# A change to a kernel

A Trainium2 kernel in Tile. Each change is traced through the code before it is run; then its result is given, and at the end why.

## The inputs

The reference program's inputs, by name, type and shape:

~~~text
L0_attn_x: float32 [8, 1024, 256]
L0_attn_Wq: float32 [16, 256, 64]
L0_attn_Wk: float32 [16, 256, 64]
L0_attn_Wv: float32 [16, 256, 64]
L0_attn_Wp: float32 [1024, 256]
L0_attn_bp: float32 [256]
L0_attn_rel_table: float32 [33, 16]
L0_ffn_W_r: float32 [256, 256]
L0_ffn_W_k: float32 [256, 256]
L0_ffn_W_v: float32 [256, 256]
L0_ffn_mu_r: float32 [256]
L0_ffn_mu_k: float32 [256]
~~~

## The kernel

This version passes the check below. Parts that the changes do not touch are left out, as marked.

~~~python
from contextlib import ExitStack
import concourse.bass as bass
import concourse.tile as tile
from concourse import mybir
from concourse.masks import make_identity
from concourse._compat import with_exitstack
F32 = mybir.dt.float32
AF = mybir.ActivationFunctionType
ALU = mybir.AluOpType
AX = mybir.AxisListType
PSUM = bass.MemoryType.PSUM
EPS = 1e-5
MAX_REL = 16
MASKED = -1e30
STEPS = ((7, 1), (6, 0), (5, 3), (4, 2))
HOP = 0.25
LANDING = 2.5
SWITCH = 0.2
ISSUE = 0.66
RECORD = {512: 0.24, 384: 0.195, 256: 0.145, 128: 0.092}
class Buf:
    def __init__(self, ring, name):
        self.ring, self.name = ring, name
        self.maker, self.tile, self.writers, self.users = None, None, [], []
        self.old = ring.owners[-ring.n] if len(ring.owners) >= ring.n else None
        self.before = ring.owners[-1] if ring.owners else None
        ring.owners.append(self)
class Ring:
    def __init__(self, pool, shape, tag, n):
        self.pool, self.shape, self.tag, self.n, self.owners = pool, shape, tag, n, []
    def __call__(self, name):
        return Buf(self, name)
class Task:
    def __init__(self, eng, cost, fn, prio, mode, banks):
        self.eng, self.cost, self.fn, self.prio, self.mode = eng, cost, fn, prio, mode
        self.banks, self.held, self.readers = banks, [], [0] * banks
        self.deps, self.makes, self.frees = [], [], []
        self.users, self.left, self.ready, self.end = [], 0, 0.0, None
class Planner:
    def __init__(self, banks, between):
        self.between = between
        self.tasks = []
        self.ready = {e: [] for e in ("pe", "sp", "act", "dve", "pool")}
        self.free = dict.fromkeys(self.ready, 0.0)
        self.mode, self.gate = None, None
        self.bank_free = dict.fromkeys(range(banks), 0.0)
    def add(self, eng, cost, fn, *deps, w=(), r=(), prio=0.0, mode="full", banks=0, frees=None):
        t = Task(eng, cost, fn, prio, mode, banks)
        t.deps = list(deps)
        if self.gate is not None:
            t.deps.append(self.gate)
        for b in r:
            b, part = b if isinstance(b, tuple) else (b, None)
            t.deps += [d for p, d in b.writers if part is None or p == part]
            b.users.append(t)
        for b in w:
            b, part = b if isinstance(b, tuple) else (b, None)
            if b.maker is None:
                b.maker = t
                t.makes.append(b)
                if b.old is not None:
                    t.deps.append(b.old.users)
                if b.before is not None:
                    t.deps.append(b.before.maker)
            elif b.maker is not t:
                t.deps.append(b.maker)
            if frees is not None and b.old is not None:
                frees[0].deps.append(b.old.users)
            if frees is not None and b.maker is not t and (frees[0], 0) not in b.maker.frees:
                frees[0].deps.append(b.maker)
            b.writers.append((part, t))
            b.users.append(t)
        if frees is not None:
            t.deps.append(frees[0])
            t.frees.append(frees)
            frees[0].readers[frees[1]] += 1
        self.tasks.append(t)
        return t
# ... lines 79 to 100 left out
    def run(self):
        new, self.tasks = self.tasks, []
        for t in new:
            deps = set()
            for d in t.deps:
                deps.update(d if isinstance(d, list) else [d])
            for d in deps - {t}:
                if d.end is None:
                    d.users.append(t)
                    t.left += 1
                else:
                    t.ready = max(t.ready, self.seen(d, t))
        for t in new:
            if not t.left:
                self.ready[t.eng].append(t)
        for _ in new:
            picks = list(filter(None, map(self.pick, self.ready)))
            if not picks:
                self.between(min(self.bank_free, key=self.bank_free.get))
                self.mode = "full"
                picks = list(filter(None, map(self.pick, self.ready)))
            start, t = min(picks, key=lambda g: g[0])
            self.ready[t.eng].remove(t)
            if t.eng == "pe":
                start += SWITCH * self.switch(t)
                self.mode = t.mode
            t.held = sorted(self.bank_free, key=self.bank_free.get)[: t.banks]
            for i in t.held:
                del self.bank_free[i]
            for b in t.makes:
                b.tile = b.ring.pool.tile(
                    b.ring.shape, F32, tag=b.ring.tag, name=b.name, bufs=b.ring.n
                )
            t.fn()
            t.end = self.free[t.eng] = start + t.cost
            for d, i in t.frees:
                d.readers[i] -= 1
                if not d.readers[i]:
                    self.bank_free[d.held[i]] = t.end + HOP
            for u in t.users:
                u.ready = max(u.ready, self.seen(t, u))
                u.left -= 1
                if not u.left:
                    self.ready[u.eng].append(u)
# ... lines 145 to 161 left out
):
    nc = tc.nc
    B, T, C = x.shape
    H, _, D = Wq.shape
    P = 128
    NT = T // P
    NC = C // P
    NPAIR = H // 2
    NCP = NT // 2
    CT = 2 * P
    HB = 512
    BW = P + MAX_REL
    WL = P - 1 + BW
    QD = 32
    NQ = P // QD
    QSCALE = D**-0.5
    NS = len(STEPS)
    assert (NT, NC) == (8, 2)
    const = ctx.enter_context(tc.tile_pool(name="const", bufs=1))
    ctx.enter_context(tc.manual_schedule())
    ident = const.tile([P, P], F32, name="ident")
    make_identity(nc, ident)
    wp_sb = const.tile([P, NPAIR, C], F32, name="wp_sb")
    wrT = const.tile([P, NC, C], F32, name="wrT")
    wkT = const.tile([P, NC, C], F32, name="wkT")
    wvT = const.tile([P, NC, C], F32, name="wvT")
    bp_bc = const.tile([P, C], F32, name="bp_bc")
    mu = const.tile([P, 2, NC], F32, name="mu")
    onem = const.tile([P, 2, NC], F32, name="onem")
    bm = const.tile([P, H, BW], F32, name="bm")
    mhalf = const.tile([P, 2], F32, name="mhalf")
    nc.gpsimd.memset(mhalf, -0.5)
    dram = ctx.enter_context(tc.tile_pool(name="dram", bufs=1, space=bass.MemoryType.DRAM))
    ps_l = ctx.enter_context(tc.tile_pool(name="ps_l", bufs=1, space=PSUM))
    ps_m = ctx.enter_context(tc.tile_pool(name="ps_m", bufs=1, space=PSUM))
    small = ctx.enter_context(tc.tile_pool(name="small", bufs=4))
    ins = ctx.enter_context(tc.tile_pool(name="ins", bufs=1))
    acts = ctx.enter_context(tc.tile_pool(name="acts", bufs=1))
    bank = [ps_m.tile([P, HB], F32, name=f"pm{i}") for i in range(4)]
# ... lines 201 to 204 left out
    add = plan.add
    def pm(t, i=0):
        return bank[t.held[i]]
    def halves(t, i=0):
        return pm(t, i).rearrange("p (k f) -> p k f", k=2)
    rows2 = [P, 2, C]
    R = {
        "xin": Ring(ins, rows2, "xin", 1),
        "xre": Ring(ins, rows2, "xre", 1),
        "wq": Ring(ins, [P, NC, P], "wq", 1),
        "wk": Ring(ins, [P, NC, P], "wk", 1),
        "wv": Ring(ins, [P, 2, NC, D], "wv", 1),
        "xn": Ring(acts, rows2, "xn", 1),
        "yn": Ring(acts, rows2, "yn", 1),
        "ao": Ring(acts, rows2, "ao", 1),
        "f": Ring(acts, rows2, "f", 1),
        "xkr": Ring(acts, [P, NC, CT], "xkr", 1),
        "xr": Ring(acts, [P, NC, CT], "xr", 1),
        "ynT": Ring(acts, [P, NC, CT + 1], "ynT", 1),
        "q": Ring(acts, [P, T], "q", 2),
        "k": Ring(acts, [P, T], "k", 2),
        "v": Ring(acts, [P, NT, P], "v", 2),
        "sl": Ring(ps_l, [P, 2, T], "sl", 1),
        "pl": Ring(acts, [P, T], "pl", 3),
        "ph": Ring(acts, [P, HB], "ph", 4),
        "carry": Ring(small, [P, NC], "carry", 2),
    }
    for n in ("ve", "nm", "rs", "nb"):
        R[n] = Ring(small, [P, 2], n, 4)
    for n in ("nmax", "rcp"):
        R[n] = Ring(small, [P, 2], n, 6)
    R["tot"] = Ring(small, [P, 2], "tot", 6)
    for c in range(NCP):
        R["oT", c] = Ring(acts, [P, CT], f"oT{c}", NPAIR)
        R["y", c] = Ring(acts, rows2, f"y{c}", 1)
    for g in range(2):
        R["xnT", g] = Ring(acts, [P, NC, HB], f"xnT{g}", 2)
    def rows_of(t, b, c):
        return t[b, c * CT : (c + 1) * CT, :].rearrange("(n p) c -> p n c", p=P)
    def load_rows(buf, b, c, prio):
        add(
            "sp",
            ISSUE,
            lambda: nc.sync.dma_start(buf.tile, rows_of(x, b, c)),
            w=[buf],
            prio=prio,
        )
    weights = {}
    def load_wqk(u, prio):
        pr = units[u][1]
        for name, w in (("q", Wq), ("k", Wk)):
            buf = weights[u, name] = R["w" + name](f"w{name}_{u}")
            def go(buf=buf, w=w):
                for cc in range(NC):
                    nc.sync.dma_start(
                        buf.tile[:, cc, :].rearrange("p (h d) -> p h d", d=D),
                        w[2 * pr : 2 * pr + 2, cc * P : (cc + 1) * P, :].rearrange(
                            "h p d -> p h d"
                        ),
                    )
            add("sp", 2 * ISSUE, go, w=[buf], prio=prio)
    def load_wv(u, prio):
        pr = units[u][1]
        buf = weights[u, "v"] = R["wv"](f"wv_{u}")
        def go():
            nc.sync.dma_start(
                buf.tile.rearrange("p h c d -> p (h c) d"),
                Wv[2 * pr : 2 * pr + 2].rearrange("h (c p) d -> p (h c) d", p=P),
            )
        add("sp", ISSUE, go, w=[buf], prio=prio)
    def norm_stats(src, what, prio):
        ve, nm = R["ve"](f"ve_{what}"), R["nm"](f"nm_{what}")
        def go():
            st = small.tile([P, 2, 6], F32, tag="st", name=f"st_{what}")
            mv = small.tile([P, 2, 2], F32, tag="mv", name=f"mv_{what}")
            for i in range(2):
                nc.vector.bn_stats(st[:, i, :], src.tile[:, i, :])
            for i in range(2):
                nc.vector.bn_aggr(mv[:, i, :], st[:, i, :])
            nc.vector.tensor_scalar(ve.tile, mv[:, :, 1], EPS, None, ALU.add)
            nc.vector.tensor_scalar(nm.tile, mv[:, :, 0], -1.0, None, ALU.mult)
        add("dve", 1.4, go, r=[src], w=[ve, nm], prio=prio + 0.5)
        return ve, nm
    def normed(dst, src, rn, what, prio):
        ve, nm = rn
        rs, nb = R["rs"](f"rs_{what}"), R["nb"](f"nb_{what}")
        def power():
            nc.gpsimd.tensor_tensor(rs.tile, ve.tile, mhalf, ALU.pow)
            nc.gpsimd.tensor_tensor(nb.tile, nm.tile, rs.tile, ALU.mult)
        add("pool", 1.0, power, r=[ve, nm], w=[rs, nb], prio=prio + 0.3)
        def go():
            for i in range(2):
                nc.gpsimd.tensor_scalar(
                    dst.tile[:, i, :],
                    src.tile[:, i, :],
                    rs.tile[:, i : i + 1],
                    nb.tile[:, i : i + 1],
                    ALU.mult,
                    ALU.add,
                )
        return add("pool", 1.1, go, r=[src, rs, nb], w=[dst], prio=prio + 0.3)
    def plus(dst, other, prio):
        def go():
            nc.gpsimd.tensor_tensor(dst.tile, dst.tile, other.tile, ALU.add)
        add("pool", 1.3, go, r=[dst, other], w=[dst], prio=prio + 0.3)
    def turned(dst, view, src, prio, part=None):
        def go():
            for k in range(2):
                for cc in range(NC):
                    nc.tensor.transpose(
                        halves(t)[:, cc, k * P : (k + 1) * P],
                        src.tile[:, k, cc * P : (cc + 1) * P],
                        ident,
                    )
# ... lines 319 to 326 left out
        )
    def stages_in(b, c, first=False):
        box = {}
        def s0(prio):
            box["x"] = (R["y", c] if first else R["xin"])(f"xin_{b}_{c}")
            load_rows(box["x"], b, c, prio)
        def s1(prio):
            box["rn"] = norm_stats(box["x"], f"in_{b}_{c}", prio)
        def s2(prio):
            box["xn"] = R["xn"](f"xn_{b}_{c}")
            normed(box["xn"], box["x"], box["rn"], f"in_{b}_{c}", prio)
        def s3(prio):
            g, i = divmod(c, 2)
            if i == 0:
                xnT[b, g] = R["xnT", g](f"xnT_{b}_{g}")
            turned(xnT[b, g], lambda t: t[:, :, i * CT : (i + 1) * CT], box["xn"], prio)
        return [s0, s1, s2, s3]
    def stages_out(b, c):
        box = {}
        def mm(k, prio):
            def go():
                for pr in range(NPAIR):
                    nc.tensor.matmul(
                        pm(t)[:, :C],
                        oT[b, pr, c].tile[:, k * P : (k + 1) * P],
                        wp_sb[:, pr, :],
                        start=(pr == 0),
                        stop=(pr == NPAIR - 1),
                    )
            t = add(
                "pe",
                3.6,
                go,
                wp_done,
                r=[oT[b, pr, c] for pr in range(NPAIR)],
                prio=prio + 0.5,
                banks=1,
            )
            add(
                "dve",
                0.35,
                lambda: nc.vector.tensor_tensor(
                    box["ao"].tile[:, k, :], pm(t)[:, :C], bp_bc, ALU.add
                ),
                w=[box["ao"]],
                frees=(t, 0),
                prio=prio - 0.3,
            )
        def s0(prio):
            box["ao"] = R["ao"](f"ao_{b}_{c}")
            mm(0, prio)
        def s1(prio):
            mm(1, prio)
            box["rn"] = norm_stats(box["ao"], f"ao_{b}_{c}", prio)
            box["x"] = R["xre"](f"xre_{b}_{c}")
            load_rows(box["x"], b, c, prio)
        def s2(prio):
            ys[b, c] = R["y", c](f"y_{b}_{c}")
            normed(ys[b, c], box["ao"], box["rn"], f"ao_{b}_{c}", prio)
            plus(ys[b, c], box["x"], prio)
        return [s0, s1, s2]
    def stages_ffn(b, c):
        box = {}
        def s0(prio):
            box["rn"] = norm_stats(ys[b, c], f"y_{b}_{c}", prio)
        def s1(prio):
            box["yn"] = R["yn"](f"yn_{b}_{c}")
            normed(box["yn"], ys[b, c], box["rn"], f"y_{b}_{c}", prio)
        def s2(prio):
            ynT = box["ynT"] = R["ynT"](f"ynT_{b}_{c}")
            if c == 0:
# ... lines 398 to 409 left out
            if c + 1 < NCP:
                new = carry[b, c] = R["carry"](f"carry_{b}_{c}")
                add(
                    "pool",
                    0.15,
                    lambda: nc.gpsimd.tensor_copy(new.tile, ynT.tile[:, :, CT]),
                    r=[ynT],
                    w=[new],
                    prio=prio,
                )
        def s3(prio):
            for w, name, tag in ((1, "xk", "xkr"), (0, "xr", "xr")):
                buf = box[name] = R[tag](f"{name}_{b}_{c}")
                def go(w=w, buf=buf):
                    for cc in range(NC):
                        nc.scalar.mul(
                            buf.tile[:, cc, :],
                            box["ynT"].tile[:, cc, 0:CT],
                            onem[:, w, cc : cc + 1],
                        )
                add("act", 0.6, go, r=[box["ynT"]], w=[buf], prio=prio + 0.5)
        def s4(prio):
            for w, name in ((1, "xk"), (0, "xr")):
                buf = box[name]
                def go(w=w, buf=buf):
                    for cc in range(NC):
                        nc.vector.scalar_tensor_tensor(
                            buf.tile[:, cc, :],
                            box["ynT"].tile[:, cc, 1 : CT + 1],
                            mu[:, w, cc : cc + 1],
                            buf.tile[:, cc, :],
                            ALU.mult,
                            ALU.add,
                        )
                add("dve", 0.8, go, r=[box["ynT"], buf], w=[buf], prio=prio + 0.5)
        def s5(prio):
            def go():
                for kk in range(NC):
                    for cc in range(NC):
                        nc.tensor.matmul(
                            halves(t)[:, kk, :],
                            wkT[:, cc, kk * P : (kk + 1) * P],
                            box["xk"].tile[:, cc, :],
                            start=(cc == 0),
                            stop=(cc == NC - 1),
                        )
            t = add("pe", 1.85, go, r=[box["xk"]], prio=prio + 0.5, banks=1)
            ka = box["ka"] = R["ynT"](f"ka_{b}_{c}")
            add(
                "act",
                0.5,
                lambda: nc.scalar.activation(ka.tile[:, :, :CT], halves(t), AF.Relu),
                w=[ka],
                frees=(t, 0),
# ... lines 464 to 475 left out
        def second(lhs, w, prio):
            def go():
                for kk in range(2):
                    for cc in range(NC):
                        nc.tensor.matmul(
                            halves(t)[:, kk, :],
                            lhs.tile[:, cc, kk * P : (kk + 1) * P],
                            w[:, cc, :],
                            start=(cc == 0),
                            stop=(cc == NC - 1),
                        )
            t = add("pe", 1.85, go, r=[lhs], prio=prio + 0.5, banks=1)
            return t
        def s6(prio):
            t = second(box["xr"], wrT, prio)
            r = box["r"] = R["xkr"](f"r_{b}_{c}")
            add(
                "act",
                0.5,
                lambda: nc.scalar.activation(r.tile, halves(t), AF.Tanh, scale=0.5),
                w=[r],
                frees=(t, 0),
                prio=prio - 0.2,
            )
        def s7(prio):
            t = second(box["ka"], wvT, prio)
            f = box["f"] = R["f"](f"f_{b}_{c}")
            add(
                "dve",
                0.65,
                lambda: nc.vector.scalar_tensor_tensor(
                    f.tile, box["r"].tile, 1.0, halves(t), ALU.add, ALU.mult
                ),
                r=[box["r"]],
                w=[f],
                frees=(t, 0),
                prio=prio - 0.3,
            )
# ... lines 514 to 527 left out
    NU = len(units)
    xnT, oT, ys, carry = {}, {}, {}, {}
    qkv, dd, blk = {}, {}, {}
    def do_qk(u, name, g, prio):
        if u >= NU:
            return
        b = units[u][0]
        if (u, name) not in qkv:
            qkv[u, name] = R[name](f"{name}_{u}")
        w, src, dst = weights[u, name], xnT[b, g], qkv[u, name]
        def go():
            for cc in range(NC):
                nc.tensor.matmul(
                    pm(t),
                    w.tile[:, cc, :],
                    src.tile[:, cc, :],
                    start=(cc == 0),
                    stop=(cc == NC - 1),
                )
        t = add("pe", 1.72, go, r=[w, src], prio=prio, banks=1)
        add(
            "act",
            0.5,
            lambda: nc.scalar.mul(
                dst.tile[:, g * HB : (g + 1) * HB], pm(t), QSCALE if name == "q" else 1.0
            ),
            w=[(dst, g)],
            frees=(t, 0),
            prio=prio - 0.5,
        )
    def do_v(u, g, prio):
        if u >= NU:
            return
        b = units[u][0]
        if (u, "v") not in qkv:
            qkv[u, "v"] = R["v"](f"v_{u}")
        w, src, dst = weights[u, "v"], xnT[b, g], qkv[u, "v"]
        n = NT // 2
        def view():
            return pm(t).rearrange("p (k f) -> p k f", f=P)
        def go():
            for k in range(n):
                for cc in range(NC):
                    nc.tensor.matmul(
                        view()[:, k, :],
                        src.tile[:, cc, k * P : (k + 1) * P],
                        w.tile[:, :, cc, :],
                        start=(cc == 0),
                        stop=(cc == NC - 1),
                    )
        t = add("pe", 1.9, go, r=[w, src], prio=prio, banks=1)
        add(
            "act",
            0.5,
            lambda: nc.scalar.copy(dst.tile[:, g * n : (g + 1) * n, :], view()),
            w=[(dst, g)],
            frees=(t, 0),
            prio=prio - 0.5,
        )
    def do_scores(u, tb, prio):
        n = (tb + 1) * P
        big = n > HB
        pr = units[u][1]
# ... lines 591 to 593 left out
        def s(hh):
            return sl.tile[:, hh, :] if big else pm(t, hh)
        def go():
            for c0 in range(0, n, HB):
                c1 = min(n, c0 + HB)
                for hh in range(2):
                    rows = slice(hh * D, (hh + 1) * D)
                    nc.tensor.matmul(
                        s(hh)[:, c0:c1],
                        q.tile[rows, tb * P : (tb + 1) * P],
                        k.tile[rows, c0:c1],
                        start=True,
                        stop=True,
                    )
# ... lines 608 to 628 left out
        for hh in range(2):
# ... lines 630 to 666 left out
        for hh in range(2):
# ... lines 668 to 671 left out
            p = z["p"][hh]
            add("pool", 0.2 + n / 1160, scale, r=[p, rcp], w=[p], prio=prio)
        return z
    def turn_long(z, prio):
        tb, n, u = z["tb"], z["n"], z["u"]
        k = tb // 2
        state = blk.setdefault(k, {"turns": [], "move": []})
        for hh in range(2):
            p = z["p"][hh]
            def go(hh=hh, p=p):
                nc.vector.transpose(
                    blocks[k][:, : tb + 1, :, tb % 2, hh, :].rearrange("p a r j -> p (a r) j"),
                    p.tile[:, :n].rearrange("p (a j) -> p a j", j=QD),
                )
            state["turns"].append(
                add("dve", 0.1 + n / 960, go, *state["move"], r=[p], prio=prio)
            )
        if tb % 2 == 0:
            d = dd[u, k] = Rd["dl"](f"d_{u}_{k}")
            def move():
                for r in range(NQ):
                    for q in range(NQ):
                        nc.sync.dma_start(
                            d.tile[r * QD : (r + 1) * QD, : 2 * k + 2, q, :, :, :].rearrange(
                                "p a t h j -> p a (t h j)"
                            ),
                            blocks[k][q * QD : (q + 1) * QD, :, r, :, :, :].rearrange(
                                "p a t h j -> p a (t h j)"
                            ),
                        )
            m = add("sp", 16 * ISSUE, move, *state["turns"], w=[d], prio=prio)
            blk[k] = {"turns": [], "move": [m]}
    def turn_short(z, prio):
        tb, u, ps = z["tb"], z["u"], z["p"]
        k, m = tb // 2, tb + 1
        if tb % 2:
            dd[u, k] = Rd[f"dh{k}"](f"d_{u}_{k}")
        d = dd[u, k]
        def turn(heads):
            def view():
                return pm(t).rearrange("p (a j) -> p a j", j=P)
            def go():
                for i, hh in enumerate(heads):
                    for j in range(m):
                        nc.tensor.transpose(
                            view()[:, i * m + j, :], ps[hh].tile[:, j * P : (j + 1) * P], ident
                        )
            def place():
                if len(heads) == 2:
                    dst = d.tile[:, :m, tb % 2, :, :]
                    src = view()[:, : 2 * m, :].rearrange("p (h a) j -> p a h j", h=2)
                else:
                    dst, src = d.tile[:, :m, tb % 2, heads[0], :], view()[:, :m, :]
                nc.scalar.copy(dst, src)
            t = add(
                "pe",
                0.11 * m * len(heads),
                go,
                r=[ps[hh] for hh in heads],
                prio=prio + 0.2,
                mode="turn",
                banks=1,
            )
            add(
                "act",
                0.07 + len(heads) * m * P * 0.00081,
                place,
                w=[d],
                frees=(t, 0),
                prio=prio - 0.2,
            )
        for heads in [(0, 1)] if 2 * m * P <= HB else [(0,), (1,)]:
            turn(heads)
    def do_av(couples, prio):
        def go():
            for i, (u, k) in enumerate(couples):
                d, v, acc = dd[u, k].tile, qkv[u, "v"].tile, pm(t, i)
                long = 2 * k + 2 > NT // 2
                for jt in range(2 * k + 2):
                    for hh in range(2):
                        rows = slice(hh * D, (hh + 1) * D)
                        if not long:
                            t0 = 0 if jt <= 2 * k else 1
                            dst = acc[rows, t0 * P : CT].rearrange("p (t j) -> p t j", j=P)
                            src = d[:, jt, t0:2, hh, :]
                        elif jt <= 2 * k:
                            dst = acc[rows, :CT].rearrange("p (g j) -> p g j", j=QD)
                            src = d[:, jt, :, :, hh, :].rearrange("p q t j -> p (q t) j")
                        else:
                            dst = acc[rows, :CT].rearrange("p (q t j) -> p q t j", t=2, j=QD)
                            dst = dst[:, :, 1, :]
                            src = d[:, jt, :, 1, hh, :]
                        nc.tensor.matmul(
                            dst,
                            v[:, jt, rows],
                            src,
                            start=(jt == 0),
                            stop=(jt == 2 * k + 1),
                        )
        t = add(
            "pe",
            sum((2 * k + 1) * 0.445 + 0.26 for _, k in couples),
            go,
            r=[dd[c] for c in couples]
            + [(qkv[u, "v"], g) for u, k in couples for g in range(k // 2 + 1)],
            prio=prio + 0.1,
            mode="cols",
            banks=len(couples),
        )
        def save(i, u, k):
            b, pr = units[u]
            o = oT[b, pr, k] = R["oT", k](f"oT_{u}_{k}")
            def go():
                src = pm(t, i)[:, :CT]
                if 2 * k + 2 > NT // 2:
                    nc.scalar.copy(
                        o.tile.rearrange("p (t q j) -> p t q j", t=2, j=QD),
                        src.rearrange("p (q t j) -> p t q j", t=2, j=QD),
                    )
                else:
                    nc.scalar.copy(o.tile, src)
            add("act", 0.3, go, w=[o], frees=(t, i), prio=prio - 0.2)
        for i, (u, k) in enumerate(couples):
            save(i, u, k)
    def start_lists(lists, prio, lag):
        n = max(len(s) + i * lag for i, s in enumerate(lists))
        for j in range(n):
            for i, s in enumerate(lists):
                if 0 <= j - i * lag < len(s):
                    s[j - i * lag](prio)
    soft = {}
    with tc.tile_pool(name="prep", bufs=1) as prep:
        tab = prep.tile([P, MAX_REL + 1, H], F32, name="tab")
# ... lines 805 to 809 left out
        for src in (W_r, W_k, W_v):
            raw = prep.tile([P, NC, C], F32, tag="raw", name="raw", bufs=3)
# ... lines 812 to 816 left out
        line = prep.tile([P, H, WL], F32, name="line")
        nc.gpsimd.memset(line[:, :, 0:P], 0.0)
        nc.gpsimd.memset(line[:, :, P + MAX_REL : WL], MASKED)
        skew = dram.tile([P, H * WL], F32, name="skew")
# ... lines 821 to 863 left out
        for half in range(2):
# ... lines 865 to 871 left out
        )
        def turn_weights(raw, dst, scale):
            def go():
                for cc in range(NC):
                    for kk in range(NC):
                        nc.tensor.transpose(
                            halves(t)[:, cc, kk * P : (kk + 1) * P],
                            raw[:, kk, cc * P : (cc + 1) * P],
                            ident,
                        )
            t = add("pe", 0.44, go, soft[0, 1]["scores"], mode="turn", banks=1)
            add("act", 0.5, lambda: nc.scalar.mul(dst, halves(t), scale), frees=(t, 0), prio=-0.5)
        for raw, dst, scale in zip(raws, (wrT, wkT, wvT), (1.0, 1.0, 0.5)):
            turn_weights(raw, dst, scale)
        plan.run()
    turnp = ctx.enter_context(tc.tile_pool(name="turnp", bufs=1))
    blocks = {}
    for k in (2, 3):
        blocks[k] = turnp.tile([P, 2 * k + 2, NQ, 2, 2, QD], F32, name=f"blocks{k}")
        nc.vector.memset(blocks[k][:, 2 * k + 1, :, 0, :, :], 0.0)
    Rd = {
        "dl": Ring(turnp, [P, NT, NQ, 2, 2, QD], "dl", 1),
        "dh0": Ring(turnp, [P, 2, 2, 2, P], "dh0", 1),
        "dh1": Ring(turnp, [P, 4, 2, 2, P], "dh1", 1),
    }
    LAST = NU * NS
    ahead = {}
    def later(step, stages):
        for i, s in enumerate(stages):
            ahead.setdefault(step + i, []).append(s)
    for b in range(B):
        end = (b + 1) * NPAIR * NS
        if b + 1 < B:
            for i, c in enumerate((0, 3, 1, 2)):
                later(end + 2 * i, stages_out(b, c))
            for c in range(NCP):
                later(end + 3 + 6 * c, stages_ffn(b, c))
                later(end - NPAIR * NS + 6 + 4 * c, stages_in(b + 1, c))
    for m in range(LAST):
        u, st = divmod(m, NS)
        if m + 1 < LAST:
            nu, nst = divmod(m + 1, NS)
            for half in range(2):
                soft[m + 1, half] = do_scores(nu, STEPS[nst][half], m)
        if st == 1 and u > 0:
            do_av([(u - 1, 2), (u - 1, 1)], m)
        if st == 3:
            do_av([(u, 3), (u, 0)], m)
            if u + 2 < NU:
                load_wqk(u + 2, m)
            if u + 1 < NU:
                load_wv(u + 1, m)
        if m + 1 < LAST:
            plan.gate = soft[m + 1, 0]["scores"]
        for s in ahead.pop(m, []):
            s(m)
        plan.gate = None
        turn_long(soft.pop((m, 0)), m)
        turn_short(soft.pop((m, 1)), m)
        if st == 0:
            do_v(u, 0, m + 0.3)
            do_qk(u + 1, "k", 0, m + 0.4)
            do_qk(u + 1, "k", 1, m + 0.6)
        elif st == 1:
            do_qk(u + 1, "q", 1, m + 0.4)
        elif st == 2:
            do_qk(u + 1, "q", 0, m + 0.4)
            do_v(u, 1, m + 0.3)
    b = B - 1
    do_av([(NU - 1, 2), (NU - 1, 1)], LAST)
    start_lists([stages_out(b, c) for c in (0, 3, 1, 2)], LAST, 2)
    start_lists([stages_ffn(b, c) for c in range(NCP)], LAST, 3)
    plan.run()
_INS = [
    "L0_attn_x",
# ... lines 947 to 958 left out
_OUTS = [((8, 1024, 256), "float32")]
def kernel(**inputs):
# ... lines 961 to 967 left out
    for name in _INS:
        a = _np.ascontiguousarray(inputs[name])
        arrays[f"in_{name}_dram"] = a
        args.append(nc.dram_tensor(f"in_{name}_dram", a.shape, _mybir.dt.from_np(a.dtype), kind="ExternalInput").ap())
    for i, (shape, dtype) in enumerate(_OUTS):
        dt = _mybir.dt.from_np(_np.dtype(dtype))
        args.append(nc.dram_tensor(f"out_{i}_dram", shape, dt, kind="ExternalOutput").ap())
# ... lines 975 to 980 left out
~~~

## The check

Each version is built for the chip and then run in the instruction-level simulator with its race detector on. The run must end, and the outputs must be finite and agree with the reference within bounds. A version can fail by a data race, a semaphore race, a deadlock, NaN or inf, wrong values, a read of memory that it has not written, or a refusal by the build. The simulator fills memory that was never written with NaN and refuses most reads of bytes that still belong to an earlier tile. Tile gives a tile its slot at its first write; tiles of one tag take their slots in the order in which the code first writes them, while other ready work may be reordered; a deadlock over slots is found when the kernel is built.

## Change 1, to the kernel above

~~~diff
--- before.py
+++ after.py
@@ -13,14 +13,15 @@
 MAX_REL = 16
 MASKED = -1e30
 STEPS = ((7, 1), (6, 0), (5, 3), (4, 2))
+GROUPS = ({3: 0, 0: 8}, {2: 0, 1: 6})
 HOP = 0.25
 LANDING = 2.5
 SWITCH = 0.2
 ISSUE = 0.66
 RECORD = {512: 0.24, 384: 0.195, 256: 0.145, 128: 0.092}
 class Buf:
-    def __init__(self, ring, name):
-        self.ring, self.name = ring, name
+    def __init__(self, ring, name, view):
+        self.ring, self.name, self.view = ring, name, view
         self.maker, self.tile, self.writers, self.users = None, None, [], []
         self.old = ring.owners[-ring.n] if len(ring.owners) >= ring.n else None
         self.before = ring.owners[-1] if ring.owners else None
@@ -28,8 +29,8 @@
 class Ring:
     def __init__(self, pool, shape, tag, n):
         self.pool, self.shape, self.tag, self.n, self.owners = pool, shape, tag, n, []
-    def __call__(self, name):
-        return Buf(self, name)
+    def __call__(self, name, view=None):
+        return Buf(self, name, view)
 class Task:
     def __init__(self, eng, cost, fn, prio, mode, banks):
         self.eng, self.cost, self.fn, self.prio, self.mode = eng, cost, fn, prio, mode
@@ -131,6 +132,8 @@
                 b.tile = b.ring.pool.tile(
                     b.ring.shape, F32, tag=b.ring.tag, name=b.name, bufs=b.ring.n
                 )
+                if b.view is not None:
+                    b.tile = b.view(b.tile)
             t.fn()
             t.end = self.free[t.eng] = start + t.cost
             for d, i in t.frees:
@@ -167,7 +170,9 @@
     NT = T // P
     NC = C // P
     NPAIR = H // 2
+    HP = NPAIR // 2
     NCP = NT // 2
+    NA = NT + 2
     CT = 2 * P
     HB = 512
     BW = P + MAX_REL
@@ -216,26 +221,25 @@
         "wv": Ring(ins, [P, 2, NC, D], "wv", 1),
         "xn": Ring(acts, rows2, "xn", 1),
         "yn": Ring(acts, rows2, "yn", 1),
-        "ao": Ring(acts, rows2, "ao", 1),
-        "f": Ring(acts, rows2, "f", 1),
         "xkr": Ring(acts, [P, NC, CT], "xkr", 1),
         "xr": Ring(acts, [P, NC, CT], "xr", 1),
         "ynT": Ring(acts, [P, NC, CT + 1], "ynT", 1),
         "q": Ring(acts, [P, T], "q", 2),
         "k": Ring(acts, [P, T], "k", 2),
-        "v": Ring(acts, [P, NT, P], "v", 2),
+        "v": Ring(acts, [P, NT, P], "v", 1),
         "sl": Ring(ps_l, [P, 2, T], "sl", 1),
         "pl": Ring(acts, [P, T], "pl", 3),
         "ph": Ring(acts, [P, HB], "ph", 4),
         "carry": Ring(small, [P, NC], "carry", 2),
     }
     for n in ("ve", "nm", "rs", "nb"):
-        R[n] = Ring(small, [P, 2], n, 4)
+        for what in ("in", "ao", "y", "f"):
+            R[n, what] = Ring(small, [P, 2], f"{n}_{what}", 2)
     for n in ("nmax", "rcp"):
         R[n] = Ring(small, [P, 2], n, 6)
     R["tot"] = Ring(small, [P, 2], "tot", 6)
     for c in range(NCP):
-        R["oT", c] = Ring(acts, [P, CT], f"oT{c}", NPAIR)
+        R["oT", c] = Ring(acts, [P, CT], f"oT{c}", HP + 1)
         R["y", c] = Ring(acts, rows2, f"y{c}", 1)
     for g in range(2):
         R["xnT", g] = Ring(acts, [P, NC, HB], f"xnT{g}", 2)
@@ -273,7 +277,7 @@
             )
         add("sp", ISSUE, go, w=[buf], prio=prio)
     def norm_stats(src, what, prio):
-        ve, nm = R["ve"](f"ve_{what}"), R["nm"](f"nm_{what}")
+        ve, nm = (R[n, what.split("_")[0]](f"{n}_{what}") for n in ("ve", "nm"))
         def go():
             st = small.tile([P, 2, 6], F32, tag="st", name=f"st_{what}")
             mv = small.tile([P, 2, 2], F32, tag="mv", name=f"mv_{what}")
@@ -287,7 +291,7 @@
         return ve, nm
     def normed(dst, src, rn, what, prio):
         ve, nm = rn
-        rs, nb = R["rs"](f"rs_{what}"), R["nb"](f"nb_{what}")
+        rs, nb = (R[n, what.split("_")[0]](f"{n}_{what}") for n in ("rs", "nb"))
         def power():
             nc.gpsimd.tensor_tensor(rs.tile, ve.tile, mhalf, ALU.pow)
             nc.gpsimd.tensor_tensor(nb.tile, nm.tile, rs.tile, ALU.mult)
@@ -341,52 +345,61 @@
                 xnT[b, g] = R["xnT", g](f"xnT_{b}_{g}")
             turned(xnT[b, g], lambda t: t[:, :, i * CT : (i + 1) * CT], box["xn"], prio)
         return [s0, s1, s2, s3]
-    def stages_out(b, c):
-        box = {}
-        def mm(k, prio):
+    def project_out(b, c, part, prio):
+        prs = range(part * HP, (part + 1) * HP)
+        if part == 0:
+            ys[b, c] = R["y", c](f"y_{b}_{c}")
+        y = ys[b, c]
+        def one(k):
             def go():
-                for pr in range(NPAIR):
+                for pr in prs:
                     nc.tensor.matmul(
                         pm(t)[:, :C],
                         oT[b, pr, c].tile[:, k * P : (k + 1) * P],
                         wp_sb[:, pr, :],
-                        start=(pr == 0),
-                        stop=(pr == NPAIR - 1),
+                        start=(pr == prs[0]),
+                        stop=(pr == prs[-1]),
                     )
             t = add(
                 "pe",
-                3.6,
+                1.85,
                 go,
                 wp_done,
-                r=[oT[b, pr, c] for pr in range(NPAIR)],
+                r=[oT[b, pr, c] for pr in prs],
                 prio=prio + 0.5,
                 banks=1,
             )
+            def plus_old():
+                dst = y.tile[:, k, :]
+                nc.vector.tensor_tensor(dst, pm(t)[:, :C], bp_bc if part == 0 else dst, ALU.add)
             add(
                 "dve",
                 0.35,
-                lambda: nc.vector.tensor_tensor(
-                    box["ao"].tile[:, k, :], pm(t)[:, :C], bp_bc, ALU.add
-                ),
-                w=[box["ao"]],
+                plus_old,
+                r=[] if part == 0 else [y],
+                w=[y],
                 frees=(t, 0),
                 prio=prio - 0.3,
             )
+        for k in range(2):
+            one(k)
+    def stages_out(b, c):
         def s0(prio):
-            box["ao"] = R["ao"](f"ao_{b}_{c}")
-            mm(0, prio)
-        def s1(prio):
-            mm(1, prio)
-            box["rn"] = norm_stats(box["ao"], f"ao_{b}_{c}", prio)
-            box["x"] = R["xre"](f"xre_{b}_{c}")
-            load_rows(box["x"], b, c, prio)
-        def s2(prio):
-            ys[b, c] = R["y", c](f"y_{b}_{c}")
-            normed(ys[b, c], box["ao"], box["rn"], f"ao_{b}_{c}", prio)
-            plus(ys[b, c], box["x"], prio)
-        return [s0, s1, s2]
+            project_out(b, c, 1, prio)
+            rn = norm_stats(ys[b, c], f"ao_{b}_{c}", prio)
+            xre = R["xre"](f"xre_{b}_{c}")
+            load_rows(xre, b, c, prio)
+            normed(ys[b, c], ys[b, c], rn, f"ao_{b}_{c}", prio + 1)
+            plus(ys[b, c], xre, prio + 1)
+        return [s0]
     def stages_ffn(b, c):
         box = {}
+        def buf(name, tag, spare):
+            if b < B - 1:
+                return R[tag](f"{name}_{b}_{c}")
+            return R[spare](
+                f"{name}_{b}_{c}", lambda t: t[:, : NC * CT].rearrange("p (k f) -> p k f", k=NC)
+            )
         def s0(prio):
             box["rn"] = norm_stats(ys[b, c], f"y_{b}_{c}", prio)
         def s1(prio):
@@ -418,30 +431,30 @@
                     prio=prio,
                 )
         def s3(prio):
-            for w, name, tag in ((1, "xk", "xkr"), (0, "xr", "xr")):
-                buf = box[name] = R[tag](f"{name}_{b}_{c}")
-                def go(w=w, buf=buf):
+            for w, name, tag, spare in ((1, "xk", "xkr", "pl"), (0, "xr", "xr", "ph")):
+                dst = box[name] = buf(name, tag, spare)
+                def go(w=w, dst=dst):
                     for cc in range(NC):
                         nc.scalar.mul(
-                            buf.tile[:, cc, :],
+                            dst.tile[:, cc, :],
                             box["ynT"].tile[:, cc, 0:CT],
                             onem[:, w, cc : cc + 1],
                         )
-                add("act", 0.6, go, r=[box["ynT"]], w=[buf], prio=prio + 0.5)
+                add("act", 0.6, go, r=[box["ynT"]], w=[dst], prio=prio + 0.5)
         def s4(prio):
             for w, name in ((1, "xk"), (0, "xr")):
-                buf = box[name]
-                def go(w=w, buf=buf):
+                dst = box[name]
+                def go(w=w, dst=dst):
                     for cc in range(NC):
                         nc.vector.scalar_tensor_tensor(
-                            buf.tile[:, cc, :],
+                            dst.tile[:, cc, :],
                             box["ynT"].tile[:, cc, 1 : CT + 1],
                             mu[:, w, cc : cc + 1],
-                            buf.tile[:, cc, :],
+                            dst.tile[:, cc, :],
                             ALU.mult,
                             ALU.add,
                         )
-                add("dve", 0.8, go, r=[box["ynT"], buf], w=[buf], prio=prio + 0.5)
+                add("dve", 0.8, go, r=[box["ynT"], dst], w=[dst], prio=prio + 0.5)
         def s5(prio):
             def go():
                 for kk in range(NC):
@@ -454,7 +467,7 @@
                             stop=(cc == NC - 1),
                         )
             t = add("pe", 1.85, go, r=[box["xk"]], prio=prio + 0.5, banks=1)
-            ka = box["ka"] = R["ynT"](f"ka_{b}_{c}")
+            ka = box["ka"] = buf("ka", "ynT", "k")
             add(
                 "act",
                 0.5,
@@ -488,7 +501,7 @@
             return t
         def s6(prio):
             t = second(box["xr"], wrT, prio)
-            r = box["r"] = R["xkr"](f"r_{b}_{c}")
+            r = box["r"] = buf("r", "xkr", "q")
             add(
                 "act",
                 0.5,
@@ -499,14 +512,14 @@
             )
         def s7(prio):
             t = second(box["ka"], wvT, prio)
-            f = box["f"] = R["f"](f"f_{b}_{c}")
+            f = box["f"] = box["r"]
             add(
                 "dve",
                 0.65,
                 lambda: nc.vector.scalar_tensor_tensor(
-                    f.tile, box["r"].tile, 1.0, halves(t), ALU.add, ALU.mult
+                    f.tile, f.tile, 1.0, halves(t), ALU.add, ALU.mult
                 ),
-                r=[box["r"]],
+                r=[f],
                 w=[f],
                 frees=(t, 0),
                 prio=prio - 0.3,
@@ -672,95 +685,56 @@
             p = z["p"][hh]
             add("pool", 0.2 + n / 1160, scale, r=[p, rcp], w=[p], prio=prio)
         return z
-    def turn_long(z, prio):
+    def turn(z, prio):
         tb, n, u = z["tb"], z["n"], z["u"]
         k = tb // 2
-        state = blk.setdefault(k, {"turns": [], "move": []})
-        for hh in range(2):
-            p = z["p"][hh]
-            def go(hh=hh, p=p):
+        g = 0 if k in GROUPS[0] else 1
+        a0 = GROUPS[g][k]
+        state = blk.setdefault(g, {"turns": [], "move": []})
+        def one(hh, p):
+            def go():
                 nc.vector.transpose(
-                    blocks[k][:, : tb + 1, :, tb % 2, hh, :].rearrange("p a r j -> p (a r) j"),
+                    blocks[g][:, a0 : a0 + tb + 1, :, tb % 2, hh, :].rearrange(
+                        "p a r j -> p (a r) j"
+                    ),
                     p.tile[:, :n].rearrange("p (a j) -> p a j", j=QD),
                 )
             state["turns"].append(
                 add("dve", 0.1 + n / 960, go, *state["move"], r=[p], prio=prio)
             )
-        if tb % 2 == 0:
-            d = dd[u, k] = Rd["dl"](f"d_{u}_{k}")
-            def move():
-                for r in range(NQ):
-                    for q in range(NQ):
-                        nc.sync.dma_start(
-                            d.tile[r * QD : (r + 1) * QD, : 2 * k + 2, q, :, :, :].rearrange(
-                                "p a t h j -> p a (t h j)"
-                            ),
-                            blocks[k][q * QD : (q + 1) * QD, :, r, :, :, :].rearrange(
-                                "p a t h j -> p a (t h j)"
-                            ),
-                        )
-            m = add("sp", 16 * ISSUE, move, *state["turns"], w=[d], prio=prio)
-            blk[k] = {"turns": [], "move": [m]}
-    def turn_short(z, prio):
-        tb, u, ps = z["tb"], z["u"], z["p"]
-        k, m = tb // 2, tb + 1
-        if tb % 2:
-            dd[u, k] = Rd[f"dh{k}"](f"d_{u}_{k}")
-        d = dd[u, k]
-        def turn(heads):
-            def view():
-                return pm(t).rearrange("p (a j) -> p a j", j=P)
-            def go():
-                for i, hh in enumerate(heads):
-                    for j in range(m):
-                        nc.tensor.transpose(
-                            view()[:, i * m + j, :], ps[hh].tile[:, j * P : (j + 1) * P], ident
-                        )
-            def place():
-                if len(heads) == 2:
-                    dst = d.tile[:, :m, tb % 2, :, :]
-                    src = view()[:, : 2 * m, :].rearrange("p (h a) j -> p a h j", h=2)
-                else:
-                    dst, src = d.tile[:, :m, tb % 2, heads[0], :], view()[:, :m, :]
-                nc.scalar.copy(dst, src)
-            t = add(
-                "pe",
-                0.11 * m * len(heads),
-                go,
-                r=[ps[hh] for hh in heads],
-                prio=prio + 0.2,
-                mode="turn",
-                banks=1,
-            )
-            add(
-                "act",
-                0.07 + len(heads) * m * P * 0.00081,
-                place,
-                w=[d],
-                frees=(t, 0),
-                prio=prio - 0.2,
-            )
-        for heads in [(0, 1)] if 2 * m * P <= HB else [(0,), (1,)]:
-            turn(heads)
-    def do_av(couples, prio):
+        for hh in range(2):
+            one(hh, z["p"][hh])
+    def shuffle(u, g, prio):
+        d = dd[u, g] = R["d"](f"d_{u}_{g}")
+        def move():
+            for r in range(NQ):
+                for q in range(NQ):
+                    nc.sync.dma_start(
+                        d.tile[r * QD : (r + 1) * QD, :, q, :, :, :].rearrange(
+                            "p a t h j -> p a (t h j)"
+                        ),
+                        blocks[g][q * QD : (q + 1) * QD, :, r, :, :, :].rearrange(
+                            "p a t h j -> p a (t h j)"
+                        ),
+                    )
+        m = add("sp", 16 * ISSUE, move, *blk[g]["turns"], w=[d], prio=prio)
+        blk[g] = {"turns": [], "move": [m]}
+    def do_av(u, g, prio):
+        if not 0 <= u < NU:
+            return
         def go():
-            for i, (u, k) in enumerate(couples):
-                d, v, acc = dd[u, k].tile, qkv[u, "v"].tile, pm(t, i)
-                long = 2 * k + 2 > NT // 2
+            for i, (k, a0) in enumerate(GROUPS[g].items()):
+                d, v, acc = dd[u, g].tile, qkv[u, "v"].tile, pm(t, i)
                 for jt in range(2 * k + 2):
                     for hh in range(2):
                         rows = slice(hh * D, (hh + 1) * D)
-                        if not long:
-                            t0 = 0 if jt <= 2 * k else 1
-                            dst = acc[rows, t0 * P : CT].rearrange("p (t j) -> p t j", j=P)
-                            src = d[:, jt, t0:2, hh, :]
-                        elif jt <= 2 * k:
+                        if jt <= 2 * k:
                             dst = acc[rows, :CT].rearrange("p (g j) -> p g j", j=QD)
-                            src = d[:, jt, :, :, hh, :].rearrange("p q t j -> p (q t) j")
+                            src = d[:, a0 + jt, :, :, hh, :].rearrange("p q t j -> p (q t) j")
                         else:
                             dst = acc[rows, :CT].rearrange("p (q t j) -> p q t j", t=2, j=QD)
                             dst = dst[:, :, 1, :]
-                            src = d[:, jt, :, 1, hh, :]
+                            src = d[:, a0 + jt, :, 1, hh, :]
                         nc.tensor.matmul(
                             dst,
                             v[:, jt, rows],
@@ -770,29 +744,29 @@
                         )
         t = add(
             "pe",
-            sum((2 * k + 1) * 0.445 + 0.26 for _, k in couples),
+            sum((2 * k + 1) * 0.445 + 0.26 for k in GROUPS[g]),
             go,
-            r=[dd[c] for c in couples]
-            + [(qkv[u, "v"], g) for u, k in couples for g in range(k // 2 + 1)],
+            r=[dd[u, g]] + [(qkv[u, "v"], h) for h in range(2)],
             prio=prio + 0.1,
             mode="cols",
-            banks=len(couples),
-        )
-        def save(i, u, k):
+            banks=2,
+        )
+        def save(i, k):
             b, pr = units[u]
             o = oT[b, pr, k] = R["oT", k](f"oT_{u}_{k}")
-            def go():
-                src = pm(t, i)[:, :CT]
-                if 2 * k + 2 > NT // 2:
-                    nc.scalar.copy(
-                        o.tile.rearrange("p (t q j) -> p t q j", t=2, j=QD),
-                        src.rearrange("p (q t j) -> p t q j", t=2, j=QD),
-                    )
-                else:
-                    nc.scalar.copy(o.tile, src)
-            add("act", 0.3, go, w=[o], frees=(t, i), prio=prio - 0.2)
-        for i, (u, k) in enumerate(couples):
-            save(i, u, k)
+            add(
+                "act",
+                0.3,
+                lambda: nc.scalar.copy(
+                    o.tile.rearrange("p (t q j) -> p t q j", t=2, j=QD),
+                    pm(t, i)[:, :CT].rearrange("p (q t j) -> p t q j", t=2, j=QD),
+                ),
+                w=[o],
+                frees=(t, i),
+                prio=prio - 0.2,
+            )
+        for i, k in enumerate(GROUPS[g]):
+            save(i, k)
     def start_lists(lists, prio, lag):
         n = max(len(s) + i * lag for i, s in enumerate(lists))
         for j in range(n):
@@ -885,15 +859,12 @@
             turn_weights(raw, dst, scale)
         plan.run()
     turnp = ctx.enter_context(tc.tile_pool(name="turnp", bufs=1))
-    blocks = {}
-    for k in (2, 3):
-        blocks[k] = turnp.tile([P, 2 * k + 2, NQ, 2, 2, QD], F32, name=f"blocks{k}")
-        nc.vector.memset(blocks[k][:, 2 * k + 1, :, 0, :, :], 0.0)
-    Rd = {
-        "dl": Ring(turnp, [P, NT, NQ, 2, 2, QD], "dl", 1),
-        "dh0": Ring(turnp, [P, 2, 2, 2, P], "dh0", 1),
-        "dh1": Ring(turnp, [P, 4, 2, 2, P], "dh1", 1),
-    }
+    blocks = []
+    for g in range(2):
+        blocks.append(turnp.tile([P, NA, NQ, 2, 2, QD], F32, name=f"blocks{g}"))
+        for k, a0 in GROUPS[g].items():
+            nc.vector.memset(blocks[g][:, a0 + 2 * k + 1, :, 0, :, :], 0.0)
+    R["d"] = Ring(turnp, [P, NA, NQ, 2, 2, QD], "d", 2)
     LAST = NU * NS
     ahead = {}
     def later(step, stages):
@@ -901,24 +872,31 @@
             ahead.setdefault(step + i, []).append(s)
     for b in range(B):
         end = (b + 1) * NPAIR * NS
+        mid = end - HP * NS
+        for i, c in enumerate((0, 3, 1, 2)):
+            later(mid + 3 + i, [lambda prio, b=b, c=c: project_out(b, c, 0, prio)])
         if b + 1 < B:
             for i, c in enumerate((0, 3, 1, 2)):
-                later(end + 2 * i, stages_out(b, c))
+                later(end + 1 + 2 * i, stages_out(b, c))
             for c in range(NCP):
-                later(end + 3 + 6 * c, stages_ffn(b, c))
-                later(end - NPAIR * NS + 6 + 4 * c, stages_in(b + 1, c))
+                ffn = stages_ffn(b, c)
+                later(end + 6 + 3 * c, [lambda prio, ffn=ffn: start_lists([ffn], prio, 1)])
+                later(end - 12 + 2 * c, stages_in(b + 1, c))
     for m in range(LAST):
         u, st = divmod(m, NS)
         if m + 1 < LAST:
             nu, nst = divmod(m + 1, NS)
             for half in range(2):
                 soft[m + 1, half] = do_scores(nu, STEPS[nst][half], m)
-        if st == 1 and u > 0:
-            do_av([(u - 1, 2), (u - 1, 1)], m)
+        if st == 0:
+            do_av(u - 1, 0, m)
+        if st == 2:
+            do_av(u - 1, 1, m)
+            do_v(u, 0, m + 0.3)
         if st == 3:
-            do_av([(u, 3), (u, 0)], m)
             if u + 2 < NU:
                 load_wqk(u + 2, m)
+            do_v(u, 1, m + 0.3)
             if u + 1 < NU:
                 load_wv(u + 1, m)
         if m + 1 < LAST:
@@ -926,21 +904,24 @@
         for s in ahead.pop(m, []):
             s(m)
         plan.gate = None
-        turn_long(soft.pop((m, 0)), m)
-        turn_short(soft.pop((m, 1)), m)
+        for half in range(2):
+            turn(soft.pop((m, half)), m)
+        if st % 2:
+            shuffle(u, st // 2, m)
         if st == 0:
-            do_v(u, 0, m + 0.3)
             do_qk(u + 1, "k", 0, m + 0.4)
             do_qk(u + 1, "k", 1, m + 0.6)
         elif st == 1:
             do_qk(u + 1, "q", 1, m + 0.4)
         elif st == 2:
             do_qk(u + 1, "q", 0, m + 0.4)
-            do_v(u, 1, m + 0.3)
     b = B - 1
-    do_av([(NU - 1, 2), (NU - 1, 1)], LAST)
-    start_lists([stages_out(b, c) for c in (0, 3, 1, 2)], LAST, 2)
-    start_lists([stages_ffn(b, c) for c in range(NCP)], LAST, 3)
+    for g in range(2):
+        do_av(NU - 1, g, LAST)
+    for c in (0, 3, 1, 2):
+        start_lists([stages_out(b, c)], LAST + 0.1 * c, 1)
+    for c in range(NCP):
+        start_lists([stages_ffn(b, c)], LAST + 0.1 * c, 1)
     plan.run()
 _INS = [
     "L0_attn_x",
~~~

### Trace

**Step 1. Inventory, in diff order.**
- `GROUPS = ({3: 0, 0: 8}, {2: 0, 1: 6})`: offsets along the `a` axis.
- `Buf`/`Ring` gain `view`; `run` applies it after `pool.tile`.
- New `HP`, and `NA` = 10.
- Rings: `ao` and `f` go, `v` 2→1, `oT` NPAIR→HP+1; `ve/nm/rs/nb` are split by kind, 2 slots each.
- `norm_stats`/`normed` pick tags by prefix.
- `project_out` accumulates into `y` in two parts; `stages_out` becomes one stage that normalises `y` in place.
- `stages_ffn`: `buf()` borrows `pl/ph/k/q` in the last batch; `f` aliases `r`.
- `turn`/`shuffle` replace `turn_long`/`turn_short`; `do_av` goes by group with 2 banks.
- `turnp`: two `blocks` of 10, and ring `d` of 2.
- Main loop: new steps for `project_out`, `stages_out`, `stages_ffn`, `stages_in`, `do_av`, `do_v`, `shuffle`; new tail.

**Step 2. Space.** Costs of 1.85 for four 256-column matmuls and 3.6 for NPAIR of them suggest NPAIR = 8, H = 16.
- Const: 512+8192+6144+1024+9216+about 96 = 25184 bytes.
- `ins`: 7168.
- `acts`: xn, yn, xkr, xr 8192; ynT 2080; q 8192; k 8192; v 4096; pl 12288; ph 8192; oT 4·5·1024 = 20480; y 8192; xnT 16384. Sum 96288.
- `turnp`: 10·2048 = 20480 per tile, four tiles, 81920.
- `small`: about 2048 with 32-byte slots.

The total is 212608 against 208 KiB = 212992. The Trainium skill's SBUF page gives that usable size only approximately. It fits by about 200 bytes on the printed tags. `do_scores` is partly left out, so an unseen tag cannot be counted.

**Step 3. Turned blocks.** Is every byte that `shuffle` moves written? Group 0: tb=7 writes a=0..7, t=1; tb=1 writes a=8..9, t=1; tb=6 writes a=0..6, t=0; tb=0 writes a=8, t=0. The missing t=0 entries are a=7 and a=9, exactly `a0 + 2 * k + 1` of the memset. Group 1: tb 5 and 4 cover a=0..5 and tb 3 and 2 cover a=6..9, with a=5 and a=9 memset. Group 0 finishes turning at st=1 and group 1 at st=3, where `shuffle(u, st // 2, m)` stands. The next unit's turns wait through `*state["move"]`. Complete.

**Step 4. `v` with one slot.** `do_v(u, 0)` is added at st=2 after `do_av(u-1, 0)` at st=0 and `do_av(u-1, 1)` just before. Its maker takes `b.old.users`, which holds both. `do_v(u,1)` precedes `load_wv(u+1)` at st=3. `do_av(u,0)` comes at the next st=0, after both halves of `v`. No cycle appears here.

**Step 5. `oT` with five slots.** Batch 0: pair 3 is saved at steps 16 (k=3,0) and 18 (k=2,1). Part 0 is added at mid+3 = 19..22 and reads pairs 0..3, all present. Pair 5's save, added at step 24 or 26, reuses pair 0 after part 0. Pair 7's saves are at 32 and 34; part 1 runs at 33 (c=0), 35 (c=3), 37 (c=1), 39 (c=2). Pair 1 of the next batch reuses pair 4 at step 40 or 42, after those. The order holds.

**Step 6. `y` in place.** Part 0 of batch 1 starts at step 51; FFN of batch 0 sits at 38, 41, 44, 47. The maker waits on `b.old.users`, a list kept by reference, so late users count. `normed(ys, ys, rn)` follows the statistics through `rs` and `nb`. `plus` follows it as a reader. FFN c=2 at 44 comes after its output stage at 39.

**Step 7. Borrowed tiles.** `t[:, : NC * CT]` is 512 columns, within `pl` (1024), `ph` (512), `k` and `q`. `ka.tile[:, :, :CT]` has the right shape. `f` over `r` is elementwise with equal access patterns, and only one tensor input is in PSUM. The end of `s7` is left out.

**Step 8. New position of `stages_in`.** The line is `later(end - 12 + 2 * c, stages_in(b + 1, c))`, and `later` puts stage i at `step + i`. The writer `turned(xnT...)` is stage 3:
- c=0: end-9
- c=1: end-7
- c=2: end-5
- c=3: end-12+6+3 = end-3

The reader is `do_qk(u + 1, "k", 1, m + 0.6)` at st=0. For the last unit of batch b, m = end-4, and unit u+1 belongs to batch b+1. Is `xnT[b+1, 1]` complete then? The Buf exists, since c=2 made it at end-5, so no KeyError arises. Only c=2's writer, columns 0:256, has been added.

**Step 9. Does the Planner catch the late writer?** In `add`, reads run `t.deps += [d for p, d in b.writers if part is None or p == part]`. That is a snapshot of the writers at the call, unlike `b.old.users`, which is appended by reference. For batch 0, end=32: the k matmul is added at step 28 with c=2's writer alone. The c=3 turn is added at step 29. As a writer that did not make the Buf, it can gain `b.maker` (c=2's task) but no dependency on readers. Nothing joins the k matmul and c=3's write. The old offset, end-32+6+4c, put c=3's turn at end-5, before the reader.

**Step 10. Which is emitted first?** The k task has prio 28.6 and no gate, since `plan.gate = None` precedes it. The c=3 chain is load at 26, statistics at 27, norm at 28, turn at 29. Its turn is added while `plan.gate` is the scores task of step 30, itself added at 29. `pick` is left out, but gate, chain and step number all put the turn later. Tile derives ordering from emission, so a matmul emitted before the write gets no wait on it; at most the later write waits for the read.

The matmul streams `src.tile[:, cc, :]`, all 512 columns. Columns 256:512 of `xnT[1,1]` lie in the second slot of a two-slot ring; batch 0 used only the first. Nobody has written those bytes, and the simulator holds NaN there. Later batches would meet old bytes.

**Step 11. Remaining readers.** `do_qk(u+1, "q", 1)` at end-3 is added after `ahead.pop(m)`, so c=3's writer is listed. `q` half 0 and both `do_v` calls come later still. `k` half 0 reads c=0 and c=1, done by end-7. Only k half 1 is exposed, once at each of the seven batch changes.

**Step 12. Weighing.** The tight space sum closes on printed tags. The finding that stands is the k projection of the first unit of batch 1, which lacks the dependency on c=3's transpose and should be emitted before it. The first symptom expected is a read of never-written SBUF in that matmul; NaN in `k` would follow from the same read. The forecast is failure by an unwritten read.

Verdict before the run: it reads memory that it has not written, or goes out of bounds (chance of passing: 5 in 100).

### Result

The version read memory that it had not written, or went out of bounds.

~~~text
RuntimeError: Attempt to read data for sbuf tensor xnT_1_1_2342 (id: 515) accessed memory that's partially uninitialized
~~~

## Trying a fix

Steps 8 to 10 found it: the message's `xnT_1_1` is batch 1, group 1, read by the k matmul of step 28 before chunk 3's turn of step 29. The suffix 2342 and id 515 identify the tensor only. Starting `stages_in` one step earlier lists that turn before its reader.

~~~diff
--- before.py
+++ after.py
@@ -882,5 +882,5 @@
                 ffn = stages_ffn(b, c)
                 later(end + 6 + 3 * c, [lambda prio, ffn=ffn: start_lists([ffn], prio, 1)])
-                later(end - 12 + 2 * c, stages_in(b + 1, c))
+                later(end - 13 + 2 * c, stages_in(b + 1, c))
     for m in range(LAST):
         u, st = divmod(m, NS)
~~~

Chunk 3's turn is now added at end-4 by `ahead.pop(m)`, before `do_qk(u + 1, "k", 1, m + 0.6)` copies the writers. The two-step spacing keeps `xin` and `xn` reuse in order, and no tile grows. The gate is the scores task of end-3, which needs nothing of batch b+1, so no cycle appears. A changed bank order or a fault hidden in the last batch's borrowed tiles remains possible; the dependencies recount cleanly, so a pass is likely. Chance of passing: 86 in 100.

The patched version passed the check.

The run confirms that adding the c=3 turn at end-4, ahead of the reader in the same step, is enough for the check; the patched version was not run on a chip. The patch cures the fault, since the read now depends on both writers. It gives up one step of the later start for all four chunks of `stages_in`. Adding `do_qk(u + 1, "k", 1, ...)` a step later, at end-3 after `ahead.pop(m)`, is another place to mend; that was not run.

## Why change 1 failed

The rule comes from the code: `t.deps += [d for p, d in b.writers if part is None or p == part]` copies only the writers already added, and a later writer of the same `Buf` gains no dependency on its readers. The same reader stands in the passing kernel, protected there by `end - NPAIR * NS + 6 + 4 * c`, which adds c=3's last stage at end-11.

A chip would be harmed too (not run): nothing makes the read follow the write, so k would be computed from leftover bytes.

The trace in hindsight. The trace reached the real cause. Step 9 decided it, by the snapshot of `b.writers`, with the additions counted in step 8. One figure in step 9 is false: "put c=3's turn at end-5". The old offset gives end-32+6+12+3 = end-11; the conclusion that it preceded the reader at end-4 stands. The 212608 bytes of step 2 and the `oT` steps of step 5 hold on recount.

Step 10 rested on the left-out `pick` for the emission order; the message and the pass of the patched version bear it out. Whether the tiles fit, which step 2 left open for tags in left-out lines, is settled: they fit, since a program was built and run. The trace named no second fault, and the run of the patched version showed none.

To carry over. When producers or readers are moved in a planner whose `add` copies the writers known at the call, check that every writer of the bytes that a reader reads is added before that reader, and count the order of the calls within one step too.
